# A change to a kernel

A Trainium2 kernel in raw Bass. Each change is traced through the code before it is run; then its result is given, and at the end why.

## The inputs

From the reference program:

~~~python
kernel_name = 'mk_flamingo_gated_d4_seqx_r4_7c7bfb'
~~~

The reference program's inputs, by name, type and shape:

~~~text
x: float32 [4, 512, 256]
ctx_1024: float32 [4, 1024, 256]
mask_BxSxS2_bf1: bool [4, 512, 1024]
g_xattn: float32 [4]
g_ffn: float32 [4]
L0_xattn_wq: float32 [256, 256]
L0_xattn_bq: float32 [256]
L0_xattn_wk: float32 [256, 256]
L0_xattn_bk: float32 [256]
L0_xattn_wv: float32 [256, 256]
L0_xattn_bv: float32 [256]
L0_xattn_wo: float32 [256, 256]
L0_xattn_bo: float32 [256]
L0_ffn_w1: float32 [1024, 256]
L0_ffn_b1: float32 [1024]
L0_ffn_w2: float32 [256, 1024]
L0_ffn_b2: float32 [256]
L1_xattn_Wq: float32 [16, 256, 16]
L1_xattn_bq: float32 [16, 16]
L1_xattn_Wk: float32 [16, 256, 16]
L1_xattn_bk: float32 [16, 16]
L1_xattn_Wv: float32 [16, 256, 16]
L1_xattn_bv: float32 [16, 16]
L1_xattn_Wo: float32 [256, 256]
L1_xattn_bo: float32 [256]
L1_ffn_kernel: bfloat16 [256, 256]
L1_ffn_input_scale: float32 [1]
L1_ffn_kernel_scale: float32 [1]
L1_ffn_bias: bfloat16 [256]
L2_xattn_W: float32 [256, 256]
L2_xattn_b: float32 [256]
L2_ffn_W_r: float32 [256, 256]
L2_ffn_W_k: float32 [256, 256]
L2_ffn_W_v: float32 [256, 256]
L2_ffn_mu_r: float32 [256]
L2_ffn_mu_k: float32 [256]
L3_xattn_Wq: float32 [256, 256]
L3_xattn_bq: float32 [256]
L3_xattn_Wk: float32 [256, 256]
L3_xattn_bk: float32 [256]
L3_xattn_Wv: float32 [256, 256]
L3_xattn_bv: float32 [256]
L3_xattn_Wo: float32 [256, 256]
L3_xattn_bo: float32 [256]
L3_ffn_Wqkv: float32 [6, 256, 3072]
L3_ffn_q_scale: float32 [6, 64]
L3_ffn_k_scale: float32 [6, 64]
L3_ffn_Wo: float32 [6, 1024, 256]
L3_ffn_ln_g: float32 [6, 256]
L3_ffn_ln_b: float32 [6, 256]
L3_ffn_W1: float32 [6, 256, 1364]
L3_ffn_b1: float32 [6, 1364]
L3_ffn_W2: float32 [6, 682, 256]
L3_ffn_b2: float32 [6, 256]
~~~

## The kernel

This version passes the check below. Parts that the changes do not touch are left out, as marked.

~~~python
from contextlib import ExitStack
import numpy as np
import concourse.bass as bass
from concourse import mybir
ALU = mybir.AluOpType
ACT = mybir.ActivationFunctionType
AX = mybir.AxisListType
F32 = mybir.dt.float32
F32R = mybir.dt.float32r
BF16 = mybir.dt.bfloat16
FP8 = mybir.dt.float8e4
U8 = mybir.dt.uint8
I32 = mybir.dt.int32
P = 128
B, S, S2, D = 4, 512, 1024, 256
C = D // P
# ... lines 17 to 21 left out
FF0 = 1024 // P
PAD = 8
ROW = PAD + S
# ... lines 25 to 29 left out
DEPTH, LHD, WIN = 6, 64, 64
INNER = H * LHD
HID = int(D * 4 * 2 / 3)
HT = -(-HID // P)
# ... lines 34 to 45 left out
def bc(ap, axis, n):
    dims = [list(d) for d in ap.ap]
    return bass.AP(ap.tensor, ap.offset, dims[:axis] + [[0, n]] + dims[axis:])
# ... lines 49 to 51 left out
        for i, (stage, u) in enumerate(self.parts):
# ... lines 53 to 57 left out
        for self.now, (stage, u) in enumerate(self.parts):
# ... lines 59 to 62 left out
def plan(order, slots, opens, closes):
    free, held, got, turns = [(s, None) for s in slots], {}, {}, {}
# ... lines 65 to 77 left out
    def wait_ge(self, sem, value):
        if self.met.get(sem.name, 0) < value:
            self.engine.wait_ge(sem, value)
            self.met[sem.name] = value
class Steps:
    def __init__(self, waits, sem):
        self.waits, self.sem, self.n = waits, sem, 0
    def __call__(self, instruction):
        self.n += 1
        instruction.then_inc(self.sem, 1)
    def join(self):
        self.waits.wait_ge(self.sem, self.n)
# ... lines 90 to 103 stand in the diff
            put(64 * n + i, ("M", (L, b, g, j // QT, j % QT)))
            put(64 * n + i + LAG, ("E", (L, b, g, j // 2, j % 2)))
# ... lines 106 to 124 left out
    def norm(L, b):
# ... lines 126 to 132 left out
    def forward0(b):
        return (norm("f0", b) + [[("f0a", (b, i)), ("f0a", (b, i + 1))] for i in range(0, FF0, 2)]
                + [[]] + [[("f0b", (b, m))] for m in range(C)])
# ... lines 136 to 151 left out
    def last_norm(b):
        return [[("kp", b)]] + norm("n", b) + [[("cp", b)]]
# ... lines 154 to 163 stand in the diff
            L, b = UNITS[n + 1]
            if b == 0:
                turns.append((t0, [("wl", f"L{L}_att")]))
            turns += [(t0 + j * 24 // 12, x) for j, x in enumerate(project(L, b))]
# ... lines 168 to 174 stand in the diff
def first_part(nc, a, at, s):
    tensor, vector, scalar, gpsimd, sync = nc.tensor, nc.vector, nc.scalar, nc.gpsimd, nc.sync
    PE, V, A, G, SP = at.PE, at.V, at.A, at.G, at.SP
    X, gates, vec, sm, psum, tokens = at.X, at.gates, at.vec, at.sm, at.psum, at.tokens
    ident, ident_b, ones_mean = at.ident, at.ident_b, at.ones_mean
# ... lines 180 to 186 stand in the diff
    at.over = S_["cp_dve"]
    parts_out = [s(f"parts_out{i}") for i in range(3)]
# ... lines 189 to 192 left out
    step = at.step
    with ExitStack() as p1:
# ... lines 195 to 200 left out
        w_ffb = psb("w_ffb", [P, C, D], BF16)
        bias_b = psb("bias_b", [P, C], BF16)
# ... lines 203 to 222 left out
        w_ff = arena[:, 0:4096]
        hidden = arena[:, 4096:8192].rearrange("p (k n) -> p k n", k=FF0)
# ... lines 225 to 232 left out
        kact = arena[:, 3584:4608].rearrange("p (k n) -> p k n", k=2)
# ... lines 234 to 239 stand in the diff
        wo = {L: w_o[:, i, :].rearrange("p (g n) -> p g n", g=G4) for L, i in ((0, 0), (1, 1), (3, 0))}
# ... lines 241 to 247 stand in the diff
        def leaves(p, table):
            return [(p, table[p[0]])] if p[0] in table else []
        def takes(p, table):
# ... lines 251 to 262 stand in the diff
                   lambda p: leaves(p, CLOSES) + ([(("acc", p[1]), "T_act")] if p[0] == "T" else []))
        two = plan(order, (0, 2, 4), lambda p: takes(p, PAIRED), lambda p: leaves(p, PAIRED))
        works = plan(order, range(3), work_opens, work_closes)
        def bank(key):
            return psum[:, one[key][0], :]
        def pair(key):
            return psum[:, two[key][0]:two[key][0] + 2, :]
        def buf(key):
            return work[:, works[key][0], :]
        def left(got, key, waits):
            before = got[key][1]
            if before:
                waits.wait_ge(S_[before[0]], before[1])
        at_ = order.at
# ... lines 277 to 290 stand in the diff
        tile_of = lambda u: at_("E", u) - 1
        def ctx_tokens(n, of=cx):
            return [of[:, c, n * S:(n + 1) * S] for c in range(C)]
        def tensor_program():
            for stage, u in order.walk():
# ... lines 296 to 298 left out
                    tensor.matmul(bank(("ln1", u)), ones_mean[:, :], buf(("ln", u, 0)), start=True, stop=True).then_inc(S_["ln1_pe"], 1)
# ... lines 300 to 303 left out
                        ins = tensor.matmul(bank(("ln2", u))[:, tt:tt + 1], buf(("ln", u, 0))[:, tt * P:(tt + 1) * P], ones_mean[:, 0:1],
                                            start=True, stop=True)
# ... lines 306 to 312 left out
                        ins = tensor.transpose(bank(("ln3", u))[:, tt * P:(tt + 1) * P], row, ident[:, :])
                    ins.then_inc(S_["ln3_pe"], 1)
                elif stage == "pj":
                    L, b, j = u
                    kind, m, n = JOBS[j]
# ... lines 318 to 324 left out
                        ins = tensor.matmul(bank(("pj", u)), w[:, c, m * P:(m + 1) * P], src[c], start=c == 0, stop=c == C - 1)
# ... lines 326 to 332 left out
                            ins = tensor.matmul(bank(("va", u))[:, k * D:(k + 1) * D], cx[:, c, kt * P:(kt + 1) * P], wv[:, c, :],
                                                start=c == 0, stop=c == C - 1)
# ... lines 335 to 352 left out
                    tensor.transpose(bank(("sh", u))[0:16, 0:P], maxes[:, n % 4, 0:16], ident[:, :]).then_inc(S_["sh_pe"], 1)
# ... lines 354 to 380 left out
                elif stage == "wo":
                    L, b, m = u
                    PE.wait_ge(S_["wo_in"], 16 * (1 + (0, 1, 3).index(L)))
                    PE.wait_ge(S_["T_pool"], at_("R", (L, b, 3, 3)) // QT)
                    left(one, ("wo", u), PE)
# ... lines 386 to 401 stand in the diff
                        ins = tensor.matmul(bank(("f0a", u)), w1[:, c, i * P:(i + 1) * P], xn[:, c, PAD:ROW], start=c == 0, stop=c == C - 1)
                    ins.then_inc(S_["f0a_pe"], 1)
                elif stage == "f0b":
                    b, m = u
                    PE.wait_ge(S_["f0a_act"], at_("f0a", (b, FF0 - 1)))
# ... lines 407 to 442 left out
                        ins = tensor.transpose(pair(("t2", u))[:, kt // 4, part], pr2[:, kt // 4, part], ident[:, :])
# ... lines 444 to 466 left out
                        ins = tensor.matmul(bank(("r2", u)), w3[:, 0, c, m * P:(m + 1) * P], mixed[:, c, :], start=c == 0, stop=c == C - 1)
# ... lines 468 to 473 left out
                        ins = tensor.matmul(bank(("r3", u)), w3[:, 2, c, m * P:(m + 1) * P], kact[:, c, :], start=c == 0, stop=c == C - 1)
                    ins.then_inc(S_["r3_pe"], 1)
        def quantize(src, dst, inv, w):
# ... lines 477 to 495 left out
            step.join()
            step(vector.tensor_tensor(aux, aux, aux, ALU.subtract))
# ... lines 498 to 504 stand in the diff
            step.join()
            for stage, u in order.walk():
                if stage == "ln1":
                    L, b = u
                    V.wait_ge(S_["ln1_pe"], at_("ln1", u))
                    i = norms.index(u)
                    if i:
                        sem, st, w = norm_left(*norms[i - 1])
                        V.wait_ge(S_[sem], at_(st, w))
                    for c in range(C):
                        ins = vector.tensor_tensor(xn[:, c, PAD:ROW], tokens(b, c), bank(("ln1", u)), ALU.subtract)
# ... lines 516 to 518 left out
                    vector.tensor_scalar(ln_stats[:, 0, :], bank(("ln2", u))[:, 0:QT], EPS, None, ALU.add).then_inc(S_["ln2_dve"], 1)
# ... lines 520 to 522 left out
                        ins = vector.tensor_tensor(xn[:, c, PAD:ROW], xn[:, c, PAD:ROW], bank(("ln3", u)), ALU.mult)
# ... lines 524 to 532 left out
                        ins = vector.tensor_tensor(values[:, 2 * k2 + k, :, 0:HD], heads(bank(("va", u))[:, k * D:(k + 1) * D]),
                                                   heads(w_att[:, 6 * D:7 * D]), ALU.add)
# ... lines 535 to 588 left out
                elif stage == "R":
# ... lines 590 to 594 left out
                    if i == QT - 1:
                        ins.then_inc(S_["R_dve"], 1)
                elif stage == "wo":
# ... lines 598 to 619 stand in the diff
                    vector.tensor_tensor(tokens(b, m), tokens(b, m), added[:, :], ALU.add).then_inc(S_["f0b_dve"], 1)
                elif stage == "qw":
                    V.wait_ge(S_["k8_in"], 16)
                    V.wait_ge(S_["f0b_pe"], 2 * B)
                    flat = w_ffb[:, :, :].rearrange("p c n -> p (c n)")
                    quantize(flat, flat, sm("inv_k"), qwork).then_inc(S_["qw_dve"], 1)
                elif stage == "q1":
# ... lines 627 to 632 left out
                    V.wait_ge(S_["ln3_dve"], at_("ln3", ("f1", b)))
                    step(vector.tensor_copy(xq[:, 2, :], xn[:, c, PAD:ROW]))
                    step.join()
                    quantize(xq[:, 2, :], xq[:, c, :], sm("inv_in"), qwork).then_inc(S_["q1_dve"], 1)
# ... lines 637 to 642 stand in the diff
                    step.join()
                    step(vector.tensor_scalar(yq[:, S:2 * S], yq[:, 0:S], bias_b[:, m:m + 1], None, ALU.add))
                    step.join()
                    vector.scalar_tensor_tensor(out=tokens(b, m), in0=yq[:, S:2 * S], scalar=gates[:, 5:6], in1=tokens(b, m),
                                                op0=ALU.mult, op1=ALU.add).then_inc(S_["m1_dve"], 1)
# ... lines 648 to 687 left out
                    vector.tensor_scalar(buf(("sg", u)), bank(("r2", u)), -80.0, None, ALU.max).then_inc(S_["r2_dve"], 1)
# ... lines 689 to 697 left out
                    step(vector.tensor_tensor(sg, bank(("r3", u)), sg, ALU.mult))
# ... lines 699 to 708 left out
        def scalar_program():
            for stage, u in order.walk():
# ... lines 711 to 739 left out
                elif stage == "T":
# ... lines 741 to 743 left out
                    if n > 3:
                        A.wait_ge(S_["wo_pe"], at_("wo", UNITS[n // 4 - 1] + (1,)))
                    scalar.activation(outs[:, g, :], bank(("acc", (L, b, g))), ACT.Copy).then_inc(S_["T_act"], 1)
                elif stage == "wo":
                    L, b, m = u
                    A.wait_ge(S_["wo_pe"], at_("wo", u))
# ... lines 750 to 772 stand in the diff
                    if b:
                        A.wait_ge(S_["f0b_pe"], at_("f0b", (b - 1, 1)))
                    scalar.activation(hidden[:, i, :], bank(("f0a", u)), ACT.Gelu, bias=vec("L0_b1", i)).then_inc(S_["f0a_act"], 1)
                elif stage == "f0b":
# ... lines 777 to 779 left out
                    scalar.activation(added[:, :], bank(("f0b", u)), ACT.Identity, bias=sm("L0_gb2", m),
                                      scale=gates[:, 4:5]).then_inc(S_["f0b_act"], 1)
# ... lines 782 to 805 left out
                elif stage == "r2":
                    A.wait_ge(S_["r2_dve"], at_("r2", u))
                    scalar.activation(buf(("sg", u)), buf(("sg", u)), ACT.Exp, scale=-1.0).then_inc(S_["r2_act"], 1)
        def added_left(waits):
            i = order.now
            for st, u in reversed(order.parts[:i]):
                if st in ("wo", "f0b"):
# ... lines 813 to 818 stand in the diff
                    L, b = u
# ... lines 820 to 825 stand in the diff
                    gpsimd.tensor_tensor(buf(("ln", u, 0)), tokens(b, 0), tokens(b, 1), ALU.add).then_inc(S_["ln0_pool"], 1)
                elif stage == "ln1":
# ... lines 828 to 833 stand in the diff
                if stage == "pj":
                    i = at_("pj", u) - 1
                    f = buf(("f", u))
                    G.wait_ge(S_["pj_act"], at_("pj", u))
                    gpsimd.tensor_tensor(f, f, parts[:, i % 3, 0, :], ALU.subtract).then_inc(S_["pj_pool"], 1)
                elif stage == "pk":
                    i = at_("pj", u) - 1
                    G.wait_ge(S_["pk_act"], at_("pk", u))
                    gpsimd.tensor_tensor(parts[:, i % 3, 2, :], buf(("f", u)), parts[:, i % 3, 1, :],
                                         ALU.subtract).then_inc(S_["pk_pool"], 1)
                elif stage == "R" and u[3] == QT - 1:
                    L, b, g, i = u
                    n = group_of[L, b, g]
# ... lines 847 to 854 stand in the diff
                        L = int(u[1])
                        if L:
                            done = (0, 3) if L == 1 else (1, 3)
                            SP.wait_ge(S_["pj_pe"], at_("pj", done + (5,)))
# ... lines 859 to 862 left out
                    elif u in ("L0_o", "L1_o", "L3_o"):
                        L = int(u[1])
                        if L == 3:
                            SP.wait_ge(S_["wo_pe"], at_("wo", (0, 3, 1)))
# ... lines 867 to 877 stand in the diff
                        SP.wait_ge(S_["va_pe"], at_("va", UNITS[n - 1] + (3,)))
                    for c in range(C):
                        sync.dma_start(cx[:, c, :], a["ctxT"][c * P:(c + 1) * P, b, :]).then_inc(S_["cx_in"], 16)
                elif stage == "pk":
                    L, b, j = u
                    kind, m, n = JOBS[j]
                    i = at_("pj", u) - 1
                    dram = (q_dram if kind == "q" else k_dram)[L, b]
                    SP.wait_ge(S_["pk_pool"], at_("pk", u))
                    sync.dma_start(dram[m * P:(m + 1) * P, :, n * S:(n + 1) * S], parts[:, i % 3, :, :]).then_inc(parts_out[i % 3], 16)
# ... lines 888 to 894 stand in the diff
                        SP.wait_ge(S_["E_pe"], at_("E", GROUPS[n - 3] + (KT - 1, 1)))
# ... lines 896 to 929 left out
                elif stage == "kp":
                    b = u
# ... lines 932 to 938 stand in the diff
        gpsimd_program()
# ... lines 940 to 944 left out
HALF = LHD // 2
def weights_of(d, g, b):
    return d, 1 if b >= B // 2 and g < 2 else 0, g
def last_order():
    turn = {}
    def put(t, *parts):
        turn.setdefault(t, []).extend(parts)
# ... lines 952 to 967 left out
    for n, (d, g, b) in enumerate(units):
        for stage, lag in (("qkv", 0), ("rot", 1), ("tr", 3), ("sc", 4), ("ex", 4), ("pt", 5), ("pv", 6), ("ot", 7)):
            for tt in range(QT):
                put(4 * n + tt + lag, (stage, (d, g, b, tt)))
# ... lines 972 to 983 stand in the diff
                put(r + 6 + 3 * (i // 2), ("fg", (d, b, i)))
# ... lines 985 to 992 left out
def last_part(nc, a, at, s):
    tensor, vector, scalar, gpsimd, sync = nc.tensor, nc.vector, nc.scalar, nc.gpsimd, nc.sync
    PE, V, A, G, SP = at.PE, at.V, at.A, at.G, at.SP
    vec, sm, psum, tokens = at.vec, at.sm, at.psum, at.tokens
    ident, ident_b, ones_mean = at.ident, at.ident_b, at.ones_mean
# ... lines 998 to 1004 stand in the diff
    with ExitStack() as p2:
# ... lines 1006 to 1041 left out
        one = plan(order, (2, 3, 4, 5, 6, 7), banks_taken, banks_left)
        two = plan(order, (0,), lambda p: [p[1]] if p[0] == "sc" else [], lambda p: [(p[1], "ex_act")] if p[0] == "ex" else [])
        def use(slots, opens, closes):
            return plan(order, range(slots),
                        lambda p: [(k, p[1][:n]) for st, n, end, ks in opens if p[0] == st and p[1][n:] in end for k in ks],
                        lambda p: [((k, p[1][:n]), sem) for st, n, end, ks, sem in closes if p[0] == st and p[1][n:] in end for k in ks])
        any_ = [()]
# ... lines 1049 to 1055 left out
        mix_at = plan(order, range(7),
                      lambda p: [p[1][:3] + (tt,) for tt in range(QT) if tt == p[1][3] + 1 or tt == p[1][3] == 0] if p[0] == "qkv" else [],
                      lambda p: [(p[1], "pv_pe")] if p[0] == "pv" else [])
        qry_at = use(1, [("tr", 4, any_, ["q"])], [("sc", 4, any_, ["q"], "sc_pe")])
# ... lines 1060 to 1068 stand in the diff
        at_ = order.at
        def left(got, key, waits):
            before = got[key][1]
            if before:
                waits.wait_ge(S_[before[0]], before[1])
        def bank(key):
            return psum[:, one[key][0], :]
        def buf(*key):
            return work[:, work_at[key][0], :]
# ... lines 1078 to 1081 left out
        def chunk(u):
            kind, j = u[0], u[-1]
# ... lines 1084 to 1091 left out
        def three(ps, wh, wl, xh, xl, first, last, moving_weights=False):
# ... lines 1093 to 1102 left out
        wide = lambda ap: ap.rearrange("p (j n) -> p j n", j=2)
# ... lines 1104 to 1115 left out
        def tensor_program():
            PE.wait_ge(S_["band_in"], 16)
            PE.wait_ge(S_["zeroed"], 1)
            for stage, u in order.walk():
# ... lines 1120 to 1163 left out
                elif stage == "pv":
# ... lines 1165 to 1167 left out
                    va, vm, pt = vals[:, val_at["v", u][0], :, :], mixed[:, mix_at[u][0], :, :], turned[:, turn_at["t", u][0], :, :]
# ... lines 1169 to 1180 left out
                elif stage == "wo":
# ... lines 1182 to 1185 left out
                    wh, wl = wout_hi[:, wout_at[w][0], :], wout_lo[:, wout_at[w][0], :]
                    for m in range(C):
                        left(one, ("wo", u, m), PE)
                        for k in range(2):
                            w0 = k * D + m * P
# ... lines 1191 to 1202 stand in the diff
                    for tt in range(QT):
                        ins = tensor.matmul(bank(("fb", u, 0))[:, tt:tt + 1], buf("n0", u)[:, tok(tt)], ones_mean[:, 0:1], start=True, stop=True)
                    ins.then_inc(S_["fb_pe"], 1)
                elif stage == "fy":
# ... lines 1207 to 1211 left out
                        ins = tensor.transpose(bank(("fy", u, 0))[:, tok(tt)], row, ident[:, :])
                    ins.then_inc(S_["fy_pe"], 1)
# ... lines 1214 to 1220 stand in the diff
                            w0 = c * 2 * HT * P + (2 * i + k) * P
                            ins = three(bank(("fh", u, 1 - k)), w12_hi[:, w0:w0 + P], w12_lo[:, w0:w0 + P], xn_hi[:, c, :], xn_lo[:, c, :],
# ... lines 1223 to 1235 left out
        def vector_program():
# ... lines 1237 to 1240 left out
            for stage, u in order.walk():
# ... lines 1242 to 1278 left out
                    vector.tensor_reduce(ss, v8(buf("sq", u)), AX.X, ALU.add).then_inc(S_["rot_dve"], 1)
# ... lines 1280 to 1309 left out
                        ins = vector.tensor_tensor(tokens(b, m), bank(("wo", u, m)), tokens(b, m), ALU.add)
# ... lines 1311 to 1316 left out
                        ins = vector.tensor_tensor(buf(f"c{c}", u), tokens(b, c, c), bank(("fa", u, 0)), ALU.subtract)
# ... lines 1318 to 1320 left out
                    vector.tensor_scalar(ln_stats[:, 0, :], bank(("fb", u, 0))[:, 0:QT], EPS, None, ALU.add).then_inc(S_["fb_dve"], 1)
                elif stage == "fy":
                    V.wait_ge(S_["fy_pe"], at_("fy", u))
                    for c in range(C):
                        xc = buf(f"c{c}", u)
# ... lines 1326 to 1332 stand in the diff
                        ins = vector.scalar_tensor_tensor(out=xn_lo[:, c, :], in0=buf(f"c{c}", u), scalar=vec(f"ln_b{d}", c),
                                                          in1=xn_hi[:, c, :].bitcast(F32), op0=ALU.add, op1=ALU.subtract)
                    ins.then_inc(S_["fc_dve"], 1)
# ... lines 1336 to 1341 left out
                    vector.scalar_tensor_tensor(out=h, in0=bank(("fh", u, 1))[0:r, :], scalar=vec(f"b1a{d}", i)[0:r, :], in1=h,
                                                op0=ALU.add, op1=ALU.mult).then_inc(S_["fg_dve"], 1)
# ... lines 1344 to 1358 left out
        def scalar_program():
            for stage, u in order.walk():
# ... lines 1361 to 1385 left out
                elif stage == "tr":
# ... lines 1387 to 1392 left out
                    for pair in range(2):
                        part = keys[:, n, pair, tt * WIN:(tt + 1) * WIN]
# ... lines 1395 to 1398 left out
                elif stage == "ex":
                    st, y, pr = soft(u), stat("norm", u)[:, 8:12], probs[:, prob_at["p", u][0], :, :]
# ... lines 1401 to 1410 left out
                elif stage == "ot":
                    d, g, b, tt = u
                    A.wait_ge(S_["ot_pe"], at_("ot", u))
                    if tt == 0 and (d, g, b) != (0, 0, 0):
                        A.wait_ge(S_["add_pe"], order.nth["wo", u[:3]] - 1)
# ... lines 1416 to 1423 stand in the diff
                    d, b = u
                    A.wait_ge(S_["fy_dve"], at_("fy", u))
                    if order.nth["fc", u] > 1:
                        A.wait_ge(S_["fh_pe"], HT * (order.nth["fc", u] - 1))
# ... lines 1428 to 1430 left out
                elif stage == "fh":
# ... lines 1432 to 1434 left out
                    if rest(stage, u):
                        A.wait_ge(S_["fh_pe"], at_("fh", u))
                    else:
                        A.wait_ge(S_["fgate_pe"], at_("fh", u) - at_("fh", u) // HT)
                    left(work_at, ("g", u), A)
# ... lines 1440 to 1446 stand in the diff
                    d, b = u
                    G.wait_ge(S_["xs_act"], at_("xs", u))
# ... lines 1449 to 1455 left out
                elif stage == "rot":
                    t1, t2, st = buf("t1", u), buf("t2", u), stat("norm", u)
                    G.wait_ge(S_["qkv_dve"], at_("qkv", u))
                    gpsimd.tensor_tensor(t1, t1, t2, ALU.add)
                    G.wait_ge(S_["rot_dve"], at_("rot", u))
                    pool_step(gpsimd.tensor_scalar(st[:, 0:8], st[:, 0:8], 1e-24, None, ALU.max))
                    pool_step.join()
                    pool_step(gpsimd.tensor_tensor(st[:, 8:16], st[:, 0:8], minus_half[:, :], ALU.pow))
# ... lines 1464 to 1469 stand in the diff
                elif stage == "fb":
                    G.wait_ge(S_["fb_dve"], at_("fb", u))
                    gpsimd.tensor_tensor(ln_stats[:, 1, :], ln_stats[:, 0, :], minus_half[:, 0:QT], ALU.pow).then_inc(S_["fb_pool"], 1)
# ... lines 1473 to 1509 left out
def build(nc, a, out):
    ctx = ExitStack()
    with ctx:
        def s(name):
            return ctx.enter_context(nc.semaphore(name))
        def sb(name, shape, dt=F32):
            return ctx.enter_context(nc.sbuf_tensor(name, shape, dt))
        tensor, vector, scalar, gpsimd, sync = nc.tensor, nc.vector, nc.scalar, nc.gpsimd, nc.sync
# ... lines 1518 to 1524 stand in the diff
        gates = sb("gates", [P, 8])
        ones_mean = sb("ones_mean", [P, P])
# ... lines 1527 to 1541 left out
        def tokens(b, c, shift=0):
            return X[:, c, b, PAD - shift:ROW - shift]
        vecs_in, x_in, gates_in, ready = s("vecs_in"), s("x_in"), s("gates_in"), s("constants_ready")
# ... lines 1545 to 1551 stand in the diff
        vector.memset(ones_mean[:, :], 1.0 / D)
# ... lines 1553 to 1555 left out
        for L, gi in (("L0", 0), ("L1", 1), ("L3", 3)):
# ... lines 1557 to 1566 left out
        step = Steps(V, at.vector_step)
        at.X, at.gates, at.vec, at.sm, at.psum, at.tokens, at.step = X, gates, vec, sm, psum, tokens, step
        at.ident, at.ident_b, at.ones_mean, at.x_in, at.x_kept, at.out = ident, ident_b, ones_mean, x_in, x_kept, out
# ... lines 1570 to 1607 left out
    for L in ("L0", "L1", "L3"):
# ... lines 1609 to 1617 left out
    for name, at in VECS.items():
# ... lines 1619 to 1623 left out
    half = np.arange(0, LHD, 2, dtype=np.float32)
# ... lines 1625 to 1627 left out
    scale = ((half + 0.4 * LHD) / (1.4 * LHD)).astype(np.float32)[None] ** power[:, None]
# ... lines 1629 to 1642 left out
    wo = i["L3_ffn_Wo"].reshape(DEPTH, 4, 4 * LHD, D)
    a["quads"] = np.stack([np.stack([np.concatenate([_layout(wqkv[d, g]), _layout(wo[d, g])], 1) for g in range(4)]) for d in range(DEPTH)])
    w1 = np.zeros((DEPTH, D, HT, 2, P), np.float32)
    w2 = np.zeros((DEPTH, HT * P, D), np.float32)
# ... lines 1647 to 1664 left out
~~~

## The check

Each version is built for the chip and then run in the instruction-level simulator with its race detector on. The run must end, and the outputs must be finite and agree with the reference within bounds. A version can fail by a data race, a semaphore race, a deadlock, NaN or inf, wrong values, a read of memory that it has not written, or a refusal by the build. The simulator fills memory that was never written with NaN and refuses most reads of bytes that still belong to an earlier tile.

## Change 1, to the kernel above

~~~diff
--- before.py
+++ after.py
@@ -90,14 +90,16 @@
 LAG = 20
 UNITS = [(L, b) for L in (0, 1, 3) for b in range(B)]
 GROUPS = [(L, b, g) for L, b in UNITS for g in range(G4)]
-CHUNKS = [(0, 0, 512, C), (0, 512, 512, C), (1, 0, D, FF0)]
+JOBS = [(kind, m, n) for m in range(C) for kind, n in (("q", 0), ("k", 0), ("k", 1))]
+MEANS = [(0, 2), (1, 3), (4, 5, 6, 7)]
 def first_order():
     turn = {}
     def put(t, *parts):
         turn.setdefault(t, []).extend(parts)
     for n in range(len(GROUPS)):
         u = GROUPS[n]
-        put(16 * n - 12 if n > 2 else -1, ("st", u))
+        if n:
+            put(16 * n - 12 if n > 2 else -1, ("st", u))
     for n, (L, b) in enumerate(UNITS):
         for i in range(64):
             g, j = i // 16, i % 16
@@ -154,10 +156,13 @@
     def middle(b):
         return forward1(b) + single(b) + forward2(b)
     loads = {2: [("wl", "L1_o")], 5: [("wl", "L2_ff"), ("wl", "L2_att"), ("qw", 0)], 6: [("wl", "L3_o")]}
-    fill = {0: [[("bz", c)] for c in range(3)], 2: forward0(0), 3: forward0(1), 4: forward0(2), 5: forward0(3),
+    signs = [[("bA", 0), ("bA", 2)], [("bA", 1), ("bA", 3)], [("bP", 0)], [("bA", 4), ("bA", 5)], [("bP", 1)], [("bA", 6), ("bA", 7)], [], [("bP", 2)]]
+    signs += [x for i in (0, 2, 1, 3, 4, 5, 6, 7) for x in ([], [("bS", i)])]
+    fill = {0: signs, 2: forward0(0), 3: forward0(1), 4: forward0(2), 5: forward0(3),
             6: middle(0), 7: middle(1), 8: middle(2), 9: middle(3), 10: last_norm(0), 11: last_norm(1)}
-    put(-3, ("wl", "L0_att"), ("wl", "L0_o"), ("wl", "L0_ff"))
+    put(-3, ("wl", "L0_att"))
     turns = [(-3, x) for x in project(0, 0)]
+    turns.insert(next(i for i, (t, x) in enumerate(turns) if ("pk", (0, 0, 2)) in x) + 1, (-3, [("st", GROUPS[0]), ("xi", 0), ("wl", "L0_o"), ("wl", "L0_ff")]))
     for n in range(len(UNITS)):
         if n + 1 < len(UNITS):
             t0 = 64 * n + LAG + 3
@@ -168,7 +173,8 @@
         items = fill.get(n, [])
         turns += [(64 * n + j * 62 // max(len(items), 30), x) for j, x in enumerate(items)]
         turns.append((64 * n + 63, loads.get(n, [])))
-    turns += [(64 * 12 + LAG + 20, x) for b in (2, 3) for x in last_norm(b)]
+    turns += [(64 * 11 + LAG + 24 + j, x) for j, x in enumerate(last_norm(2))]
+    turns += [(64 * 12 + LAG + 20, x) for x in last_norm(3)]
     for t, x in turns:
         put(t, *x)
     return Order(p for t in sorted(turn) for p in turn[t])
@@ -180,7 +186,7 @@
     order = first_order()
     S_ = {name: s(name) for name in (
         "ln0_pool ln1_pe ln1_dve ln1_act ln1_pool ln2_pe ln2_dve ln2_pool ln3_pe ln3_dve half_set pj_pe pj_f pj_act pj_pool pk_act pk_pool va_pe va_dve mc_dve M_pe M_dve sha_dve "
-        "sh_pe sh_dve E_pe E_act PV_pe T_act R_dve T_pool wo_pe wo_act wo_dve bz_abs bz_pe bz_mean bz_sign bz_dve bz_end "
+        "sh_pe sh_dve E_pe E_act PV_pe T_act R_dve T_pool wo_pe wo_act wo_dve bA_act bP_pe bP_act bS_act bS_pool xs_in "
         "f0a_pe f0a_act f0b_pe f0b_act f0b_dve qw_dve q1_dve m1_pe m1_dve ep_pe ep_act s2_pe s2_dve s2_act s3_dve t2_pe t2_act "
         "v2_pe v2_dve mx_dve k2_pe k2_dve k2_act r2_pe r2_dve r2_act r3_pe r3_dve cp_dve "
         "att_in wo_in ff_in l2ff_in l2att_in k8_in bias_in cx_in cx2_in ctok_in").split()}
@@ -234,6 +240,9 @@
         qwork = [arena[:, 4608 + i * S:4608 + (i + 1) * S] for i in range(4)]
         xq = arena[:, 6656:7424].bitcast(BF16).rearrange("p (c n) -> p c n", c=3)
         yq = arena[:, 7680:8192].bitcast(BF16)
+        magnitudes = hidden
+        ff_slot = lambda i: w_ff[:, i * S:(i + 1) * S]
+        sign_at = lambda i: {0: 2, 2: 2, 1: 3, 3: 3, 4: 5, 5: 6, 6: 5, 7: 6}[i]
         w1 = w_ff[:, 0:FF0 * D].rearrange("p (c n) -> p c n", c=C)
         w2 = w_ff[:, FF0 * D:2 * FF0 * D].rearrange("p (k n) -> p k n", k=FF0)
         wq, wk, wv = (w_att[:, i * 2 * D:(i + 1) * 2 * D].rearrange("p (c n) -> p c n", c=C) for i in range(3))
@@ -241,7 +250,7 @@
         wt = l2_att[:, :].rearrange("p (c n) -> p c n", c=C)
         kst = [st[:, 0:2 * S2].bitcast(BF16).rearrange("p (h n) -> p h n", h=4) for st in stacks]
         qst = [st[:, 2 * S2:3 * S2].bitcast(BF16).rearrange("p (h n) -> p h n", h=4) for st in stacks]
-        CLOSES = {"ln1": "ln1_dve", "ln2": "ln2_dve", "ln3": "ln3_dve", "pj": "pj_f", "va": "va_dve", "sh": "sh_dve", "wo": "wo_act", "bz": "bz_mean",
+        CLOSES = {"ln1": "ln1_dve", "ln2": "ln2_dve", "ln3": "ln3_dve", "pj": "pj_f", "va": "va_dve", "sh": "sh_dve", "wo": "wo_act", "bP": "bP_act",
                   "f0a": "f0a_act", "f0b": "f0b_act", "m1": "m1_dve", "ep": "ep_act", "v2": "v2_dve", "k2": "k2_dve", "r2": "r2_dve",
                   "r3": "r3_dve"}
         PAIRED = {"M": "M_dve", "E": "E_act", "s2": "s2_act", "t2": "t2_act"}
@@ -251,12 +260,12 @@
             return [p] if p[0] in table else []
         def work_opens(p):
             stage, u = p
-            names = {"ln0": [("ln", u, 0)], "ln1": [("ln", u, 1)], "pj": [("f", u)], "bz": [("bz", u, i) for i in range(2)], "r2": [("sg", u)]}
+            names = {"ln0": [("ln", u, 0)], "ln1": [("ln", u, 1)], "pj": [("f", u)], "r2": [("sg", u)]}
             return names.get(stage, [])
         def work_closes(p):
             stage, u = p
             names = {"ln2": [(("ln", u, i), "ln2_pe") for i in range(2)], "pk": [(("f", u), "pk_pool")],
-                     "bz": [(("bz", u, i), "bz_end") for i in range(2)], "r3": [(("sg", u), "r3_dve")]}
+                     "r3": [(("sg", u), "r3_dve")]}
             return names.get(stage, [])
         one = plan(order, (6, 7),
                    lambda p: takes(p, CLOSES) + ([("acc", p[1][:3])] if p[0] == "PV" and p[1][3] == 0 else []),
@@ -277,14 +286,13 @@
         norms = [u for stage, u in order.parts if stage == "ln1"]
         def norm_left(L, b):
             if L in (0, 1, 3):
-                return "pj_pe", "pj", (L, b, 1)
+                return "pj_pe", "pj", (L, b, 3)
             return {"f0": ("f0a_pe", "f0a", (b, FF0 - 1)), "f1": ("q1_dve", "q1", (b, 1)), "x2": ("ep_pe", "ep", (b, 1, 2)),
                     "f2": ("mx_dve", "mx", b), "n": ("cp_dve", "cp", b)}[L]
         def x_after(L, b):
             return {0: None, "f0": ("wo_dve", "wo", (0, b, 1)), 1: ("f0b_dve", "f0b", (b, 1)), "f1": ("wo_dve", "wo", (1, b, 1)),
                     "x2": ("m1_dve", "m1", (b, 1)), "f2": ("v2_dve", "v2", (b, QT - 1)), 3: ("r3_dve", "r3", (b, 1)),
                     "n": ("wo_dve", "wo", (3, b, 1))}[L]
-        JOBS = [("q", 0, 0), ("q", 1, 0), ("k", 0, 0), ("k", 0, 1), ("k", 1, 0), ("k", 1, 1)]
         group_of = {u: n for n, u in enumerate(GROUPS)}
         unit_of = {u: n for n, u in enumerate(UNITS)}
         STACK_DMAS = 16 * (2 * len(PAIRS) + 1)
@@ -386,16 +394,17 @@
                     for g in range(G4):
                         ins = tensor.matmul(bank(("wo", u)), wo[L][:, g, m * P:(m + 1) * P], outs[:, g, :], start=g == 0, stop=g == G4 - 1)
                     ins.then_inc(S_["wo_pe"], 1)
-                elif stage == "bz":
-                    half, n0, n, nc_ = CHUNKS[u]
-                    left(one, ("bz", u), PE)
-                    for c in range(nc_):
-                        PE.wait_ge(S_["bz_abs"], BZ[u] + c + 1)
-                        tensor.matmul(bank(("bz", u))[:, 0:n], ones_mean[:, :], buf(("bz", u, 0))[:, 0:n],
-                                      start=c == 0, stop=c == nc_ - 1).then_inc(S_["bz_pe"], 1)
+                elif stage == "bP":
+                    PE.wait_ge(S_["bA_act"], max(at_("bA", i) for i in MEANS[u]))
+                    left(one, ("bP", u), PE)
+                    n = D if u == 2 else S
+                    chunks = [magnitudes[:, i, j * n:(j + 1) * n] for i in MEANS[u] for j in range(S // n)]
+                    for i, part in enumerate(chunks):
+                        ins = tensor.matmul(bank(("bP", u))[:, 0:n], ones_mean[:, :], part, start=i == 0, stop=i == len(chunks) - 1)
+                    ins.then_inc(S_["bP_pe"], 1)
                 elif stage == "f0a":
                     b, i = u
-                    PE.wait_ge(S_["bz_end"], len(CHUNKS))
+                    PE.wait_ge(S_["bS_pool"], 8)
                     PE.wait_ge(S_["ln3_dve"], at_("ln3", ("f0", b)))
                     left(one, ("f0a", u), PE)
                     for c in range(C):
@@ -498,7 +507,6 @@
             step.join()
             return vector.tensor_tensor(dst, big, aux, ALU.add)
         def vector_program():
-            V.wait_ge(S_["bias_in"], 16)
             vector.memset(minus_half[:, :], -0.5).then_inc(S_["half_set"], 1)
             step(vector.memset(xn[:, :, 0:PAD], 0.0))
             step(vector.memset(values[:, :, :, :], 1.0))
@@ -598,22 +606,6 @@
                     L, b, m = u
                     V.wait_ge(S_["wo_act"], at_("wo", u))
                     vector.tensor_tensor(tokens(b, m), tokens(b, m), added[:, :], ALU.add).then_inc(S_["wo_dve"], 1)
-                elif stage == "bz":
-                    half, n0, n, nc_ = CHUNKS[u]
-                    w = (w1, w2)[half]
-                    ab, sg = buf(("bz", u, 0))[:, 0:n], buf(("bz", u, 1))[:, 0:n]
-                    V.wait_ge(S_["bz_mean"], u + 1)
-                    for c in range(nc_):
-                        V.wait_ge(S_["bz_sign"], BZ[u] + c + 1)
-                        step(vector.tensor_tensor(sg, sg, ab, ALU.mult))
-                        step.join()
-                        step(vector.tensor_tensor(sg, sg, w[:, c, n0:n0 + n], ALU.subtract))
-                        step.join()
-                        ins = vector.tensor_tensor(w[:, c, n0:n0 + n], w[:, c, n0:n0 + n], sg, ALU.add)
-                        if c < nc_ - 1:
-                            ins.then_inc(S_["bz_dve"], 1)
-                        else:
-                            ins.then_inc(S_["bz_end"], 1)
                 elif stage == "f0b":
                     b, m = u
                     V.wait_ge(S_["f0b_act"], at_("f0b", u))
@@ -637,6 +629,7 @@
                 elif stage == "m1":
                     b, m = u
                     V.wait_ge(S_["m1_pe"], at_("m1", u))
+                    V.wait_ge(S_["bias_in"], 16)
                     if m or b:
                         V.wait_ge(S_["m1_dve"], at_("m1", u) - 1)
                     step(vector.tensor_scalar(yq[:, 0:S], bank(("m1", u)), sm("s_both"), None, ALU.mult))
@@ -750,23 +743,17 @@
                     added_left(A)
                     scalar.activation(added[:, :], bank(("wo", u)), ACT.Identity, bias=sm(f"L{L}_gbo", m),
                                       scale=gates[:, L:L + 1]).then_inc(S_["wo_act"], 1)
-                elif stage == "bz":
-                    half, n0, n, nc_ = CHUNKS[u]
-                    w, extra = ((w1, 1.0), (w2, D / (FF0 * P)))[half]
-                    ab, sg = buf(("bz", u, 0))[:, 0:n], buf(("bz", u, 1))[:, 0:n]
+                elif stage == "bA":
                     A.wait_ge(S_["ff_in"], 16)
-                    for i in range(2):
-                        left(works, ("bz", u, i), A)
-                    for c in range(nc_):
-                        if BZ[u] + c:
-                            A.wait_ge(S_["bz_pe"], BZ[u] + c)
-                        scalar.activation(ab, w[:, c, n0:n0 + n], ACT.Abs).then_inc(S_["bz_abs"], 1)
-                    A.wait_ge(S_["bz_pe"], BZ[u] + nc_)
-                    scalar.activation(ab, bank(("bz", u))[:, 0:n], ACT.Copy, scale=extra).then_inc(S_["bz_mean"], 1)
-                    for c in range(nc_):
-                        if c:
-                            A.wait_ge(S_["bz_dve"], BZ[u] - u + c)
-                        scalar.activation(sg, w[:, c, n0:n0 + n], ACT.Sign).then_inc(S_["bz_sign"], 1)
+                    scalar.activation(magnitudes[:, u, :], ff_slot(u), ACT.Abs).then_inc(S_["bA_act"], 1)
+                elif stage == "bP":
+                    n, extra = (D, D / (FF0 * P)) if u == 2 else (S, 1.0)
+                    A.wait_ge(S_["bP_pe"], at_("bP", u))
+                    scalar.activation(magnitudes[:, MEANS[u][0], 0:n], bank(("bP", u))[:, 0:n], ACT.Copy, scale=extra).then_inc(S_["bP_act"], 1)
+                elif stage == "bS":
+                    if at_("bS", u) > 1:
+                        A.wait_ge(S_["bS_pool"], at_("bS", u) - 1)
+                    scalar.activation(magnitudes[:, sign_at(u), :], ff_slot(u), ACT.Sign).then_inc(S_["bS_act"], 1)
                 elif stage == "f0a":
                     b, i = u
                     A.wait_ge(S_["f0a_pe"], at_("f0a", u))
@@ -813,6 +800,7 @@
                     waits.wait_ge(S_[st + "_dve"], at_(st, u))
                     break
         def gpsimd_program():
+            pool_step = at.pool_step
             G.wait_ge(S_["half_set"], 1)
             for stage, u in order.walk():
                 if stage == "ln0":
@@ -820,6 +808,8 @@
                     if x_after(L, b):
                         sem, st, w = x_after(L, b)
                         G.wait_ge(S_[sem], at_(st, w))
+                    elif b:
+                        G.wait_ge(S_["xs_in"], 16 * C * (B - 1))
                     else:
                         G.wait_ge(at.x_in, 16 * C)
                     left(works, ("ln", u, 0), G)
@@ -828,6 +818,18 @@
                     G.wait_ge(S_["ln1_act"], at_("ln1", u))
                     sq = [buf(("ln", u, c)) for c in range(C)]
                     gpsimd.tensor_tensor(sq[0], sq[0], sq[1], ALU.add).then_inc(S_["ln1_pool"], 1)
+                elif stage == "bS":
+                    k = next(i for i, x in enumerate(MEANS) if u in x)
+                    n = D if k == 2 else S
+                    wide = lambda x: x.rearrange("p (j n) -> p j n", n=n)
+                    sg, w, mean = wide(magnitudes[:, sign_at(u), :]), wide(ff_slot(u)), bc(magnitudes[:, MEANS[k][0], 0:n], 1, S // n)
+                    G.wait_ge(S_["bP_act"], at_("bP", k))
+                    G.wait_ge(S_["bS_act"], at_("bS", u))
+                    pool_step(gpsimd.tensor_tensor(sg, sg, mean, ALU.mult))
+                    pool_step.join()
+                    pool_step(gpsimd.tensor_tensor(sg, sg, w, ALU.subtract))
+                    pool_step.join()
+                    gpsimd.tensor_tensor(w, w, sg, ALU.add).then_inc(S_["bS_pool"], 1)
                 elif stage == "ln2":
                     G.wait_ge(S_["ln2_dve"], at_("ln2", u))
                     gpsimd.tensor_tensor(ln_stats[:, 1, :], ln_stats[:, 0, :], minus_half[:, :], ALU.pow).then_inc(S_["ln2_pool"], 1)
@@ -847,8 +849,6 @@
                     G.wait_ge(S_["R_dve"], n + 1)
                     gpsimd.tensor_tensor(outs[:, g, :], outs[:, g, :], sums[:, :], ALU.mult).then_inc(S_["T_pool"], 1)
         def sync_program():
-            sync.dma_start(bias_b[:, :], a["L1f_bias"]).then_inc(S_["bias_in"], 16)
-            sync.dma_start(w_ffb[:, :, :], a["L1f_w"]).then_inc(S_["k8_in"], 16)
             for stage, u in order.walk():
                 if stage == "wl":
                     if u in ("L0_att", "L1_att", "L3_att"):
@@ -867,11 +867,17 @@
                         sync.dma_start(w_o[:, int(L == 1), :], a[f"L{L}_att"][:, 6 * D:10 * D]).then_inc(S_["wo_in"], 16)
                     elif u == "L0_ff":
                         sync.dma_start(w_ff, a[u]).then_inc(S_["ff_in"], 16)
+                        sync.dma_start(bias_b[:, :], a["L1f_bias"]).then_inc(S_["bias_in"], 16)
+                        sync.dma_start(w_ffb[:, :, :], a["L1f_w"]).then_inc(S_["k8_in"], 16)
                     elif u == "L2_ff":
                         SP.wait_ge(S_["f0b_pe"], 2 * B)
                         sync.dma_start(arena[:, 0:6 * D], a[u]).then_inc(S_["l2ff_in"], 16)
                     else:
                         sync.dma_start(l2_att[:, :], a[u]).then_inc(S_["l2att_in"], 16)
+                elif stage == "xi":
+                    for b in range(1, B):
+                        for c in range(C):
+                            sync.dma_start(X[:, c, b, PAD:ROW], a["xT"][c * P:(c + 1) * P, b, :]).then_inc(S_["xs_in"], 16)
                 elif stage == "cx":
                     b, n = u[1], unit_of[u]
                     if n:
@@ -888,7 +894,7 @@
                 elif stage == "st":
                     L, b, g = u
                     n = group_of[u]
-                    for j in range(6):
+                    for j in range(3 * (g // 2), 3 * (g // 2) + 3):
                         i = at_("pj", (L, b, j)) - 1
                         SP.wait_ge(parts_out[i % 3], 16 * (i // 3 + 1))
                     if n > 2:
@@ -932,7 +938,6 @@
                     SP.wait_ge(S_["wo_dve"], at_("wo", (3, b, 1)))
                     for c in range(C):
                         sync.dma_start(at.x_kept[c * P:(c + 1) * P, b, :], tokens(b, c)).then_inc(kept[b], 16)
-        BZ = [sum(CHUNKS[i][3] for i in range(n)) for n in range(len(CHUNKS))]
         tensor_program()
         vector_program()
         scalar_program()
@@ -972,12 +977,12 @@
         put(4 * n + 11, ("wo", (d, g, b)))
     for d in range(DEPTH):
         for b in range(B):
-            r = 64 * d + 32 * (b // 2) + 36 + 14 * (b % 2)
-            norm = [r, r + 1, r + 2, r + 3]
+            r = 64 * d + 32 * (b // 2) + 37 + 14 * (b % 2)
+            norm = [r - 1, r, r + 1, r + 2, r + 3, r + 4]
             if (d, b) == (DEPTH - 1, B - 1):
                 r -= 6
-                norm = [r - 2, r - 1, r, r + 4]
-            for t, stage in zip(norm, ("fa", "fb", "fy", "fc")):
+                norm = [r - 3, r - 2, r - 1, r, r + 4, r + 4]
+            for t, stage in zip(norm, ("fo", "fa", "fb", "fy", "fc", "fd")):
                 put(t, (stage, (d, b)))
             for i in range(HT):
                 put(r + 5 + 3 * (i // 2), ("fh", (d, b, i)))
@@ -998,7 +1003,7 @@
     order = last_order()
     S_ = {name: s(name) for name in (
         "xs_act xs_pool lq_dve lq_pool rt_dve qk_pe qkv_pe sq_act qkv_act qkv_dve rot_dve rot_pool tr_pe tr_act sc_pe sc_dve ex_act "
-        "pt_pe pt_act pv_pe pv_dve ot_pe ot_act ot_dve add_pe add_dve fa_pe fa_dve fa_act fa_pool fb_pe fb_dve fb_pool fy_pe fy_dve fc_act fc_dve "
+        "pt_pe pt_act pv_pe pv_dve ot_pe ot_act ot_dve add_pe add_dve fo_pool fa_pe fa_dve fa_act fa_pool fb_pe fb_dve fb_pool fy_pe fy_dve fc_act fc_dve "
         "fgate_pe fh_pe fh_act fg_dve fi_dve fg_pool fw_pe fx_dve band_in rt_in zeroed fin_dve kept_in written").split()}
     staged_in = [s(f"staged_in{i}") for i in range(2)]
     step = at.step
@@ -1060,9 +1065,10 @@
         prob_at = use(2, [("ex", 4, any_, ["p"])], [("pt", 4, any_, ["p"], "pt_pe")])
         turn_at = use(2, [("pt", 4, any_, ["t"])], [("pv", 4, any_, ["t"], "pv_pe")])
         out_at = use(2, [("pv", 4, any_, ["o"])], [("ot", 4, any_, ["o"], "ot_pe")])
-        work_at = use(9, [("qkv", 4, any_, ["sq", "t1", "t2"]), ("fh", 3, any_, ["g"]), ("fa", 2, any_, ["n0", "n1", "c0", "c1"])],
+        work_at = use(9, [("qkv", 4, any_, ["sq", "t1", "t2"]), ("fh", 3, any_, ["g"]), ("fo", 2, any_, ["n0"]),
+                          ("fa", 2, any_, ["n1", "c0", "c1"])],
                       [("rot", 4, any_, ["sq"], "rot_dve"), ("rot", 4, any_, ["t2"], "rot_pool"), ("tr", 4, any_, ["t1"], "tr_pe"),
-                       ("fg", 3, any_, ["g"], "fg_pool"), ("fb", 2, any_, ["n0", "n1"], "fb_pe"), ("fc", 2, any_, ["c0", "c1"], "fc_dve")])
+                       ("fg", 3, any_, ["g"], "fg_pool"), ("fb", 2, any_, ["n0", "n1"], "fb_pe"), ("fd", 2, any_, ["c0", "c1"], "fc_dve")])
         stat_at = use(6, [("qkv", 4, any_, ["norm"])], [("ex", 4, any_, ["norm"], "ex_act")])
         soft_at = use(4, [("sc", 4, any_, ["soft"])], [("pv", 4, any_, ["soft"], "pv_dve")])
         stage_at = plan(order, range(2), lambda p: [p] if p[0] == "lq" else [], lambda p: [(p, "lq_pool")] if p[0] == "lq" else [])
@@ -1191,12 +1197,9 @@
                             ins = three(bank(("wo", u, m)), wh[:, w0:w0 + P], wl[:, w0:w0 + P], att_hi[:, k, :], att_lo[:, k, :], k == 0, k == 1)
                     ins.then_inc(S_["add_pe"], 1)
                 elif stage == "fa":
-                    d, b = u
-                    PE.wait_ge(S_["add_dve"], at_("wo", (d, 3, b)))
+                    PE.wait_ge(S_["fo_pool"], at_("fo", u))
                     left(one, ("fa", u, 0), PE)
-                    for c in range(C):
-                        ins = tensor.matmul(bank(("fa", u, 0)), ones_mean[:, :], tokens(b, c, c), start=c == 0, stop=c == C - 1)
-                    ins.then_inc(S_["fa_pe"], 1)
+                    tensor.matmul(bank(("fa", u, 0)), ones_mean[:, :], buf("n0", u), start=True, stop=True).then_inc(S_["fa_pe"], 1)
                 elif stage == "fb":
                     PE.wait_ge(S_["fa_pool"], at_("fa", u))
                     left(one, ("fb", u, 0), PE)
@@ -1214,7 +1217,7 @@
                 elif stage == "fh":
                     d, b, i = u
                     PE.wait_ge(S_["lq_pool"], loaded(("f", d), 5))
-                    PE.wait_ge(S_["fc_dve"], at_("fc", (d, b)))
+                    PE.wait_ge(S_["fc_dve"], at_("fd", (d, b)))
                     for k, sem in ((1, "fgate_pe"), (0, "fh_pe"))[rest(stage, u):]:
                         left(one, ("fh", u, 1 - k), PE)
                         for c in range(C):
@@ -1326,7 +1329,7 @@
                         ins = vector.scalar_tensor_tensor(out=xc, in0=xc, scalar=vec(f"ln_g{u[0]}", c), in1=bank(("fy", u, 0)),
                                                           op0=ALU.mult, op1=ALU.mult)
                     ins.then_inc(S_["fy_dve"], 1)
-                elif stage == "fc":
+                elif stage == "fd":
                     d, b = u
                     V.wait_ge(S_["fc_act"], at_("fc", u))
                     for c in range(C):
@@ -1416,8 +1419,8 @@
                     scalar.activation(att_hi[:, :, tok(tt)], wide(bank(("ot", u, 0))[:, 0:2 * P]), ACT.Copy).then_inc(S_["ot_act"], 1)
                 elif stage == "fa":
                     A.wait_ge(S_["fa_dve"], at_("fa", u))
-                    for c in range(C):
-                        left(work_at, (f"n{c}", u), A)
+                    left(work_at, ("n1", u), A)
+                    for c in range(C):
                         ins = scalar.activation(buf(f"n{c}", u), buf(f"c{c}", u), ACT.Square)
                     ins.then_inc(S_["fa_act"], 1)
                 elif stage == "fc":
@@ -1440,7 +1443,7 @@
                     gate = bank(("fh", u, 1 if rest(stage, u) else 0))[lo:lo + r, :]
                     scalar.activation(buf("g", u)[0:r, :], gate, ACT.Gelu, bias=vec(f"b1g{d}", i)[lo:lo + r, :]).then_inc(S_["fh_act"], 1)
         def gpsimd_program():
-            pool_step = Steps(G, at.pool_step)
+            pool_step = at.pool_step
             G.wait_ge(S_["zeroed"], 1)
             for stage, u in order.walk():
                 if stage == "xs":
@@ -1464,6 +1467,11 @@
                     pool_step.join()
                     k = t1[:, 4 * LHD:8 * LHD].rearrange("p (h d) -> p h d", h=4)
                     gpsimd.tensor_tensor(k, k, bc(st[:, 12:16], 2, LHD), ALU.mult).then_inc(S_["rot_pool"], 1)
+                elif stage == "fo":
+                    d, b = u
+                    G.wait_ge(S_["add_dve"], at_("wo", (d, 3, b)))
+                    left(work_at, ("n0", u), G)
+                    gpsimd.tensor_tensor(buf("n0", u), tokens(b, 0, 0), tokens(b, 1, 1), ALU.add).then_inc(S_["fo_pool"], 1)
                 elif stage == "fa":
                     G.wait_ge(S_["fa_act"], at_("fa", u))
                     gpsimd.tensor_tensor(buf("n0", u), buf("n0", u), buf("n1", u), ALU.add).then_inc(S_["fa_pool"], 1)
@@ -1518,7 +1526,7 @@
         at = Shared()
         at.PE, at.V, at.A, at.G, at.SP = (Waiting(e) for e in (tensor, vector, scalar, gpsimd, sync))
         PE, V, A, G, SP = at.PE, at.V, at.A, at.G, at.SP
-        at.vector_step, at.pool_step = s("vector_step"), s("pool_step")
+        at.vector_step, at.pool_step = s("vector_step"), Steps(at.G, s("pool_step"))
         psum = ctx.enter_context(nc.psum_tensor("psum", [P, 8, 512], F32))
         X = sb("x_resid", [P, C, B, ROW])
         vecs = sb("vecs", [P, N_VECS])
@@ -1545,7 +1553,7 @@
         sync.dma_start(vecs[:, :], a["vecs"]).then_inc(vecs_in, 16)
         sync.dma_start(ident[:, :], a["ident"]).then_inc(vecs_in, 16)
         for c in range(C):
-            sync.dma_start(X[:, c, :, PAD:ROW], a["xT"][c * P:(c + 1) * P, :, :]).then_inc(x_in, 16)
+            sync.dma_start(X[:, c, 0, PAD:ROW], a["xT"][c * P:(c + 1) * P, 0, :]).then_inc(x_in, 16)
         A.wait_ge(vecs_in, 32)
         scalar.activation(gates[:, 0:8], vecs[:, VECS["g_x"]:VECS["g_x"] + 8], ACT.Tanh).then_inc(gates_in, 1)
         vector.memset(X[:, :, :, 0:PAD], 0.0)
~~~

### Trace

1. Hunks in order.
- `JOBS` is global and m-major, `MEANS` is new and `CHUNKS` goes. `("st", GROUPS[0])` moves to just after `("pk", (0,0,2))`.
- `fill[0]` becomes bA/bP/bS. `xi`, `L0_o` and `L0_ff` load later. `last_norm(2)` moves to turns 748+j.
- Six bz semaphores are replaced by bA_act, bP_pe, bP_act, bS_act, bS_pool and xs_in.
- `magnitudes` and `ff_slot` alias the arena; `sign_at` names a slot of `magnitudes`. The bz keys leave the bank and work plans.
- `norm_left` names job 3. PE, A and G get new bP/bA/bS bodies. The `bias_in` wait moves to m1.
- ln0 waits on xs_in for b>0. `st` waits on three jobs. Bias and w_ffb loads move behind L0_ff. The x load is split by b.
- Second part: stages fo and fd, n0 opened at fo, c0/c1 closed at fd, r one later, one shared `pool_step`.

2. Job order. JOBS now reads q0, k00, k01, q1, k10, k11. `xn` is read by the q jobs, so its last reader is index 3, and `return "pj_pe", "pj", (L, b, 3)` names it. k10 and k11 read cx instead. The L1/L3 weight reload waits on `done + (5,)`, still the last job.

3. Stack loads. For g=0,1 the loop `range(3 * (g // 2), 3 * (g // 2) + 3)` gives 0..2, and for g=2,3 it gives 3..5. A group holds a quarter of the 256 rows, so g=0,1 lie in rows 0..127 (m=0) and g=2,3 in m=1. These are the jobs waited for. First trip: i=0,1,2, each slot's semaphore >=16. Unit 1, g=2: i=9,10,11, values 64 on each of the three. Can a later DMA on the slot supply the count? That would need slot i%3 rewritten while its earlier DMA is in flight. The wait guarding that write stands in left-out lines and is unchanged.

4. Does SP block on itself at `st` GROUPS[0]? It stands after the turn holding pk 2. If project issues jobs by rising index, pk 0 and pk 1 are earlier on SP. The body of project is left out. GROUPS[1] and GROUPS[2] go at turn -1, after everything at -3. The loop puts the rest in rising n, so the E_pe wait on n-3 keeps its meaning.

5. Could the stronger norm_left wait deadlock V? If a later norm's ln1 stood between pj 1 and pj 3 in the order, the assertion in `at` would stop the build first. In unit 2, forward0's norm starts at 128, while project for that unit starts at 64+23=87 with two turns per item. Middle fills overlap project more closely, and the lists of `norm`, `single` and `project` are left out. No printed line shows such an interleaving, so this remains a residual risk.

6. Weight slots. w1 is columns 0..2047 as c=2, n=1024: c=0 fills slots 0,1 and c=1 fills 2,3. Means for columns 0..511 need slots 0 and 2, and for 512..1023 slots 1 and 3. w2 is 2048..4095 with 256-wide rows, two per slot, in slots 4..7. `MEANS` matches. bP 0 runs 2 matmuls of 512 columns, while bP 2 runs 8 of 256 with scale 256/1024 over ones_mean = 1/256. Each output is at most one bank, and one group is open at a time in it.

7. Magnitude reuse. A writes |w| into slots 0..7, and PE waits for `max(at_("bA", i) ...)`: bP 0 waits bA_act>=3 at most (order 0,2,1,3 gives 2), bP 1 waits 4, bP 2 waits 8. After bP_pe, A writes the means into 0, 1 and 4. Signs go to 2,2,3,3,5,6,5,6 for u=0,2,1,3,4,5,6,7, never onto a mean. They overwrite magnitudes PE has read, since A passed the bP_pe waits earlier in its stream. Each sign write waits `bS_pool` >= at-1: none first, 4 for u=4, 7 for u=7. So G has finished the previous slot.

8. Pool body. G waits bP_act and bS_act, multiplies, joins, subtracts, joins, adds into w. Every same-engine read-after-write that needs it has a join. Operands are SBUF, and `bc(..., 1, S // n)` gives [P,1,512] or [P,2,256], matching `wide`. The result w+(sign·mean−w) is the removed formula. The Trainium skill's GPSIMD page bars PSUM from this engine, and no operand is there.

9. Who reads the weights next? f0a waits `bS_pool` >= 8. A's write of `hidden`, the same bytes as magnitudes, waits f0a_pe, so it follows G. fill 0 has 24 items, ending near turn 47. forward0 starts at 128.

10. Loads. x_in still receives two increments of 16, matching `16 * C`. xs_in receives 3·2·16=96, matching `16 * C * (B - 1)`. Only the full total is waited for, as the skill's DMA page demands. V reads tokens(b) after ln0_pool through ln1_pe. bias_b is read at m1 below the new wait, and w_ffb in qw below k8_in. The printed start of vector_program touches neither.

11. last_norm(2) at 748 onward. Unit 10's last E is at turn 640+63+20=723, leaving 25 turns before `kp`. last_norm(1) starts at 704 with spacing of about two turns, so its cp is probably past before 748. The exact list is left out. xn reuse is in any case guarded by cp_dve.

12. Second part. G writes n0 after add_dve and `left(work_at, ("n0", u), G)`. PE multiplies it by ones_mean, and A's square into n0 waits fa_dve, which follows fa_pe. n1 has its own left. Summing first equals the two old matmuls up to rounding, and the shifts (0,0) and (1,1) match `tokens(b, c, c)`. V's fd waits fc_act, whose A side waited for fh_pe, so xn_lo is free. c0/c1 close at fd with fc_dve, which fd increments.

13. Work slots. Norm spans r-1..r+4, fh starts at r+5, and the previous fg ends at r+12 against the next fo at r+13. So g never overlaps n/c except at the last unit: r=397, fo at 394, fd at 401, earlier fh up to 400. By then qkv has ended (383), leaving 4+2 buffers of 9. First fo is at 36. Hidden fw/fx turns move by one, and their neighbours are unprinted.

14. `Steps(at.G, s("pool_step"))` follows the assignment of at.G, and one running count serves both parts. The semaphore total grows by one.

15. Weighing: no printed line yields a race or a wrong value. The riskiest new access is G's in-place update of `ff_slot(u)` beside the reused `magnitudes`. It is closed by `A.wait_ge(S_["bS_pool"], at_("bS", u) - 1)` and `PE.wait_ge(S_["bS_pool"], 8)`. The leftover doubt is a deadlock or a missing slot from hidden schedule lists. The forecast is a pass.

Verdict before the run: it passes the check (chance of passing: 77 in 100).

### Result

The version failed with a data race.

~~~text
RaceCondition: Single-core race (core 0)
WRITE(x_resid) without proper synchronization with prior op READ(x_resid) which is Pool instruction #2298, but this WRITE is only synchronized with Pool instructions through #2297.
Prior Instruction I-64040 :  PL TensorTensor wait:S[add_dve]>=89 out=[dt.float32@lwork_set+512:[[4608, 128], [1, 512]]] in=[dt.float32@x_resid_set+1048:[[4160, 128], [1, 512]], dt.float32@x_resid_set+3127:[[4160, 128], [1, 512]]] op=AluOpType.add  update:S[fo_pool]++1
Current Instruction I-50972 : DVE TensorTensor wait:S[add_pe]>=95 out=[dt.float32@x_resid_set+1048:[[4160, 128], [1, 512]]] in=[dt.float32@psum_set+2048:[[4096, 128], [1, 512]], dt.float32@x_resid_set+1048:[[4160, 128], [1, 512]]] op=AluOpType.add 
~~~

## Trying a fix

Offset 1048 is `tokens(2, 0)`: 2·520+8; 3127 is `tokens(2, 1, 1)`. The Pool add is stage fo for b=2 and waits `add_dve`>=89. The DVE write is a wo addition for b=2, waiting `add_pe`>=95. Depth 5 holds wo counts 81..96, its second half 89..96. So `at_("wo", (d, 3, b))` names the first b=2 unit of that half, not the last: likely the left-out unit list runs g downwards there, as `weights_of` suggests. Units 91, 93 and 95 still write those tokens. Moving the read from PE's fa to Pool's fo set the race off; earlier depths likely passed through Pool's waits on later units, which depth 5 lacks. The wait must cover all four groups, for b=3 too; a maximum at fo does so whatever their order.

~~~diff
--- before.py
+++ after.py
@@ -1470,5 +1470,5 @@
                 elif stage == "fo":
                     d, b = u
-                    G.wait_ge(S_["add_dve"], at_("wo", (d, 3, b)))
+                    G.wait_ge(S_["add_dve"], max(at_("wo", (d, g, b)) for g in range(4)))
                     left(work_at, ("n0", u), G)
                     gpsimd.tensor_tensor(buf("n0", u), tokens(b, 0, 0), tokens(b, 1, 1), ALU.add).then_inc(S_["fo_pool"], 1)
~~~

For depth 5, b=2 the wait becomes 95, which the DVE write to `tokens(2, 1)` right after the reported one raises, so the read follows both; b=3 gets 96. Those wo parts stand at turns 387 and 391, before fo at 388 and 394, so no wait points forward and no deadlock is expected. No buffer or count changes. The remaining risk is a second fault in the last norms or a left-out `add_dve` increment unlike one per unit. Chance of passing: 86 in 100.

The patched version passed the check.

The run confirms that waiting for all four groups closes the race and that no second fault appears in the check; the patched version was not run on a chip. It does not confirm that g runs downwards in the second half, nor what covered earlier depths: both are guesses at left-out lines, given as likely. The patch cures the fault. It gives up only a `fo` start before the last residual add, and that start was the error.

## Why change 1 failed

Engines run in parallel and order only by semaphores, as the skill's architecture page says. The waits that order a read must therefore reach at least the last write of the bytes read, and turn order alone does not stand in for them.

The old reader was PE, with the same group-3 wait; what protected it there is not printed, likely another PE wait on VectorE. A chip could be harmed too (not run): the mean could miss a late group's part.

The trace in hindsight. Step 12 went wrong. It wrote "G writes n0 after add_dve" and took the wait on `at_("wo", (d, 3, b))` to mean that all four groups had been added. It never asked which group comes last for each b, or which later `wo` writes the tokens that `fo` reads.

The printed `return d, 1 if b >= B // 2 and g < 2 else 0, g` is the clue. Groups 2 and 3 keep one weight key for both halves, while groups 0 and 1 get a second key in the second half. That points to a second half that starts on the weights still held and ends on group 0 or 1.

Step 12 also accepted the reader's move from PE to Pool without asking what else had ordered the old read. Step 13 had already noted that `qkv` ends at 383; the last `rot` is one turn later, so no `rot` wait of Pool is left at turn 388. Step 15 then named the in-place update of `ff_slot(u)` as the riskiest new access and passed over Pool's new read of X. The recount of semaphores in step 14 holds.

To carry over. When a read moves to another engine with its old wait copied, check that the awaited count, or another wait of the new engine, covers the last write that must come before the read, for every batch, including batches whose groups run in another order; waits of the old engine do not move with it.
